# A change to a kernel

A Trainium2 kernel in raw Bass. Each change is traced through the code before it is run; then its result is given, and at the end why.

## The inputs

The reference program's inputs, by name, type and shape:

~~~text
x: float32 [1250, 512]
src: int32 [20000]
dst: int32 [20000]
L0_gnn_W: float32 [512, 512]
L0_gnn_a: float32 [1024, 1]
L0_gnn_base_w: float32 [512, 512]
L0_gnn_spline_w: float32 [512, 512, 8]
L1_gnn_W: float32 [3, 512, 512]
L1_gnn_b: float32 [3, 512]
L1_gnn_gamma: float32 [3, 512]
L1_gnn_beta: float32 [3, 512]
~~~

## The kernel

This version passes the check below. Parts that the changes do not touch are left out, as marked.

~~~python
from contextlib import ExitStack
import concourse.bass as bass
from concourse import mybir
F32 = mybir.dt.float32
F32R = mybir.dt.float32r
F16 = mybir.dt.float16
I32 = mybir.dt.int32
ALU = mybir.AluOpType
ACT = mybir.ActivationFunctionType
AX = mybir.AxisListType.X
P = 128
N = 1250
D = 512
E = 20000
LAYERS = 3
NT = -(-N // P)
NP = NT * P
DC = D // P
NG = 3
G = 418
NGP = NG * G
TAIL = N - (NT - 1) * P
LASTG = N - (NG - 1) * G
SUB = 16
STEPS = NP // SUB
WIN = 4
GRP = 4
GROUPS = STEPS // GRP
VIS = GRP * WIN
MOV = NT * SUB
CP = 80
CHUNKS = 2 * CP
SLOTS = STEPS * WIN
# ... lines 34 to 36 left out
BUFS = 3
SPAN = 256
LOTS = CHUNKS // VIS
SPL = 8
KB = SPL + 1
BLK = DC * D
INV_STEP = 2.5
LEAK = 0.2
EPS = 1e-5
PAIR = 2
UNITS = KB * DC // PAIR
HALVES = DC // PAIR
TWINS = SPL // 2
TURNS = TWINS * HALVES
RING = 6
# ... lines 52 to 58 stand in the diff
def build(nc, x, xT, src_flat, dst_flat, WT, a_c, wk, gwT, gvec, outT):
    c16_dram = nc.dram_tensor("c16_scratch", (P, NT, NP), F16, kind="Internal").ap()
    x1_dram = nc.dram_tensor("x1_scratch", (D, N), F32, kind="Internal").ap()
    with ExitStack() as ctx:
        def sem(name):
            return ctx.enter_context(nc.semaphore(name))
        base = 16512
        used = {}
        def at(name, col, shape, dt):
            size = 1
            for s in shape:
                size *= s
            size = size * (2 if dt == F16 else 4)
            used[name] = (col, col + -(-size // 4))
            return nc.alloc_sbuf_tensor_at(name, [P, *shape], dt, offset=base + 4 * col)
        Z1, Z2, Z3, Z4, Z5 = 0, 12800, 31232, 36352, 50432
        CT = at("CT", Z1, [NT, NP], F16)
        C16 = at("C16", Z1 + 6400, [NT, NP], F16)
        Wt = at("Wt", Z1, [DC, D], F32)
        AB = at("AB", Z1 + 2048, [2 * DC, P], F32)
        JSQ = at("JSQ", Z1 + 3072, [BLK], F16)
        JST = at("JST", Z1 + 4096, [2, D], F16)
        XT = at("XT", Z1, [DC, NGP], F32)
# ... lines 82 to 88 stand in the diff
        C9 = at("C9", Z2 + 12288, [NP], F16)
        GWf = at("GWf", Z4 + 11520, [DC, D], F32)
        GWL = at("GWL", Z2 + 16384, [DC, D], F32R)
        XR = at("XR", Z2, [DC, NGP], F32)
        hx = at("hx", Z3, [NT, D], F32)
        EX = at("EX", Z1 + 11424, [3, G], F32)
        AGG = at("AGG", Z3, [DC, NGP], F32)
        Z = at("Z", Z3, [DC, NGP], F32)
        hH = at("hH", Z4, [NT, D], F16)
        hL = at("hL", Z4 + 2560, [NT, D], F16)
        OR = at("OR", Z4 + 5120, [BUFS, VIS, P], F16)
# ... lines 100 to 111 stand in the diff
        kr, ka, kb = kx[:, 0:3, :], kx[:, 3:5, :], kx[:, 5:7, :]
        ks2 = [at("ks0", Z1 + 11424, [UC], F32), at("ks1", Z1 + 5024, [UC], F32)]
        kh2 = at("kh", Z4 + 5856, [2, 2, UC], F16)
        kh = [kh2[:, 0, :, :], kh2[:, 1, :, :]]
        km = at("km", Z4 + 8368, [UC], F16)
        BHL = at("BHL", Z1 + 6400, [RING, 2, PAIR, G], F16)
        sq2 = at("sq2", Z4, [2, DC, G], F32)
        lnx = at("lnx", Z4 + 2 * DC * G, [2, G], F32)
        lnp = at("lnp", Z4 + 2 * DC * G + 840, [G], F32)
# ... lines 121 to 126 left out
        def small(name, shape, dt=F32):
# ... lines 128 to 131 left out
        ones = small("ones", [P])
        ident16 = small("ident16", [P], F16)
        ones16 = small("ones16", [P], F16)
# ... lines 135 to 143 left out
        tiny = small("tiny", [2])
        mv = small("mv", [3, NT])
        lnr = small("lnr", [2, NT])
        st = small("st", [2, NT])
        mx = small("mx", [6, NT])
        tb = small("tb", [2])
        wss = small("wss", [KB])
        wsc = small("wsc", [4])
        dvc = small("dvc", [NT])
# ... lines 153 to 157 left out
        RDN = small("RDN", [G])
        dvb_at = z5[0]
        dvb = small("dvb", [NP])
# ... lines 161 to 169 left out
        kwin = at("kwin", Z4 + 2560, [SLOTS, FAN], F16)
        rwin = at("rwin", Z4 + 3200, [SLOTS, FAN], F16)
        Sel = at("Sel", Z4 + 3840, [2, SLOTS], F16)
        dF = at("dF", Z4 + 4160, [2, P + 1], F32)
        low_i = at("low_i", Z4 + 4424, [2, P], I32)
        row_i = at("row_i", Z4 + 4680, [2, P], I32)
        BF = at("BF", Z4 + 4936, [2, STEPS + 1], F16)
        w_i = at("w_i", Z1 + 6400, [2, P], I32)
        j_i = at("j_i", Z1 + 6656, [2, P], I32)
# ... lines 179 to 185 stand in the diff
        pads_set = sem("pads_set")
        consts_set = sem("consts_set")
        consts2_set = sem("consts2_set")
# ... lines 189 to 210 left out
        g_kcur = sem("g_kcur")
        g_copied = sem("g_copied")
        sub_counted = sem("sub_counted")
# ... lines 214 to 220 stand in the diff
        degs_done = sem("degs_done")
        degs_out = sem("degs_out")
        ln_rowstd = sem("ln_rowstd")
        dvb_set = sem("dvb_set")
# ... lines 225 to 227 left out
        ln_sqadded = sem("ln_sqadded")
        dv_spread = sem("dv_spread")
        ln_std = sem("ln_std")
# ... lines 231 to 243 stand in the diff
        pq_cols = sem("pq_cols")
        t_cols = sem("t_cols")
        counts_final = sem("counts_final")
        pq_set = sem("pq_set")
# ... lines 248 to 251 left out
        att_low = sem("att_low")
        agg_unit = sem("agg_unit")
        agg_out = sem("agg_out")
        rden_set = sem("rden_set")
        xpad_set = sem("xpad_set")
        sumsq_set = sem("sumsq_set")
        sumsq_done = sem("sumsq_done")
        wscale_set = sem("wscale_set")
        wk_high = sem("wk_high")
        wk_low = sem("wk_low")
        c16_out = sem("c16_out")
        c16_in = sem("c16_in")
        den_out = sem("den_out")
# ... lines 265 to 305 left out
        def fanned(index, n):
            return bass.AP(index.tensor, index.offset, [index.ap[0], index.ap[1], [0, n // FAN], [1, FAN]])
        def down(col):
# ... lines 309 to 314 stand in the diff
            return WK0[:, u, :, :] if u < 2 else WKh[:, u - 2, :, :]
        def raw_weights(u):
            return WKf[:, u // 2, u % 2 * (BLK // 2):(u % 2 + 1) * (BLK // 2)]
# ... lines 318 to 331 left out
        def _(sp):
# ... lines 333 to 338 left out
            sp.dma_start(hx[:, 0:NT - 1, :], x[0:(NT - 1) * P, :].rearrange("(t p) d -> p t d", p=P)).then_inc(x_in, 16)
            sp.dma_start(hx[0:TAIL, NT - 1, :], x[(NT - 1) * P:N, :]).then_inc(x_in, 16)
            sp.dma_start(Wt[:, :, :], WT.rearrange("(c p) d -> p c d", p=P)).then_inc(att_in, 16)
            for i in range(KB):
                if i >= 1:
                    sp.wait_ge(wk_in, 16 * i)
                sp.dma_start(WKf[:, i, :].rearrange("p (c o) -> p c o", c=DC),
                             wk[i * D:(i + 1) * D, :].rearrange("(c p) o -> p c o", p=P)).then_inc(wk_in, 16)
# ... lines 347 to 352 left out
            for l in range(LAYERS):
# ... lines 354 to 358 left out
                if l == 0:
                    sp.wait_ge(k_used, NG * UNITS + RING)
                    sp.wait_ge(c16_out, 16)
                    sp.dma_start(C16[:, 0:NT - 1, :], c16_dram[:, 0:NT - 1, :]).then_inc(c16_in, 16)
# ... lines 363 to 373 left out
        def _(pool):
            nc.gpsimd.memset(hx[:, NT - 1, :], 0.0).then_inc(pads_set, 1)
# ... lines 376 to 386 left out
            pool.drain()
            nc.gpsimd.affine_select(out=ident[:, :], in_=ident[:, :], compare_op=ALU.not_equal, fill=1.0, base=0,
                                    pattern=[[-1, P]], channel_multiplier=1)
            pool.drain()
# ... lines 391 to 400 stand in the diff
                pool.wait_ge(gw_high, l + 1)
                nc.gpsimd.tensor_tensor(GWL[:, :, :], GWf[:, :, :], GWH[:, :, :].bitcast(F32), ALU.subtract
                                        ).then_inc(gw_low, 1)
            pool.wait_ge(wk_low, 2 * KB)
            split_weights(0)
            pool.wait_ge(k_used, NG * UNITS + RING)
            nc.gpsimd.memset(XH[:, :, NGP:NP].bitcast(F32), 0.0).then_inc(xpads_zero, 1)
            nc.gpsimd.memset(XL[:, :, NGP:NP].bitcast(F32), 0.0).then_inc(xpads_zero, 1)
            for t in range(NT):
                pool.wait_ge(cf_copied, t + 1)
                d = CF[:, t, t * P:(t + 1) * P]
                nc.gpsimd.tensor_tensor(d, d.bitcast(F32), ident[:, :], ALU.add).then_inc(cf_set, 1)
# ... lines 413 to 416 left out
        def _(act):
            act.wait_ge(keys_done, 1)
            for k0, k1 in ((0, VIS), (VIS, SLOTS)):
                nc.scalar.copy(kwin[:, k0:k1, :], wide(bank[:, 5, k0:k1], FAN)).then_inc(kwin_set, 1)
            def copy_group(n):
                act.wait_ge(sub_counted, n + 1)
# ... lines 423 to 425 left out
                nc.scalar.copy(dst, src).then_inc(sub_copied, 1)
            def statistics(t):
# ... lines 428 to 430 left out
                act.drain()
                nc.scalar.mul(mv[:, 1, t:t + 2], mv[:, 0, t:t + 2], -1.0 / D)
                act.drain()
                for i in range(2):
                    nc.scalar.activation(JST[:, i, :], hx[:, t + i, :], ACT.Square, bias=mv[:, 1, t + i:t + i + 1],
                                         accum_out=mv[:, 2, t + i:t + i + 1])
                act.drain()
            def activations(t):
                act.wait_ge(ln_rows, 1)
                for i in (t, t + 1):
                    nc.scalar.activation(hx[:, i, :], hx[:, i, :], ACT.Relu, bias=lnr[:, 1, i:i + 1],
                                         scale=lnr[:, 0, i:i + 1]).then_inc(h_rows, 1)
            def rounded(t):
                act.wait_ge(h_rows, t + 1)
                nc.scalar.copy(hH[:, t, :], hx[:, t, :]).then_inc(h_high, 1)
            def sum_squares(i, out):
                act.wait_ge(wk_in, 16 * (i + 1))
                if i >= 1:
                    act.wait_ge(squares, i)
                nc.scalar.activation(out[:, :], WKf[:, i, :], ACT.Square, accum_out=wss[:, i:i + 1]).then_inc(squares, 1)
            for n in range(GROUPS):
# ... lines 452 to 454 left out
                if n == 10:
                    nc.scalar.activation(lnr[:, 0, :], mv[:, 2, :], ACT.Sqrt, bias=tiny[:, 1:2], scale=1.0 / D
# ... lines 457 to 463 stand in the diff
                    for t in range((n - 18) * 5, (n - 17) * 5):
                        rounded(t)
                if n in EARLY_SQUARES:
                    sum_squares(EARLY_SQUARES.index(n), JSQ)
# ... lines 468 to 506 stand in the diff
                if n + 1 < NG * NT:
# ... lines 508 to 519 stand in the diff
            def as_half(ap):
                return ap.rearrange("p (c n) -> p c n", c=PAIR)
            def middle(n):
# ... lines 523 to 525 left out
                nc.scalar.activation(as_half(kr[:, n % 3, :]), agg_half(g, h), ACT.Abs, bias=cen[:, j:j + 1],
                                     scale=INV_STEP).then_inc(k_far, 1)
            def nearest(n):
                act.wait_ge(k_far, n + 1)
                nc.scalar.activation(kr[:, n % 3, :], kr[:, n % 3, :], ACT.Abs, bias=cen[:, 4:5]).then_inc(k_near, 1)
# ... lines 531 to 550 left out
            def silu_of(g, h):
                act.wait_ge(agg_out, (g + 1) * DC)
                scratch_free(silu_item(g, h))
                nc.scalar.activation(as_half(ks(silu_item(g, h))[:, :]), agg_half(g, h), ACT.Silu).then_inc(k_silu, 1)
            def silu_high(g, h):
                act.wait_ge(k_silu, g * HALVES + h + 1)
                act.wait_ge(k_used, silu_unit(g, h) + 1)
                nc.scalar.copy(BHL[:, silu_unit(g, h) % RING, 0, :, :], as_half(ks(silu_item(g, h))[:, :])
                               ).then_inc(k_high, 1)
            def turn_high(n):
                act.wait_ge(k_val, n + 1)
                if n >= 2:
                    act.wait_ge(k_lower, n - 1)
                nc.scalar.copy(kh[n % 2][:, 0, :], ks(turn_item(n))[:, :]).then_inc(k_high, 1)
# ... lines 565 to 594 stand in the diff
                    silu_of(2, 0)
                    turn_high(n - 1)
# ... lines 597 to 613 left out
            def deviation(g):
# ... lines 615 to 617 left out
                nc.scalar.activation(rst[:, g % 2, :], bank[:, 6 + g % 2, 0:G], ACT.Sqrt, bias=tiny[:, 1:2],
                                     scale=1.0 / D).then_inc(ln_std, 1)
# ... lines 620 to 679 left out
        def _(dve):
# ... lines 681 to 730 left out
            def order_check():
# ... lines 732 to 734 left out
                V.tensor_scalar(flat2(jrise[0:CP, :, :]), flat2(drise[0:CP, :, :]), 0.0, None, ALU.is_lt, ALU.add,
                                accum_out=flag[0:CP, 0:1])
                V.tensor_tensor(rises[0:1, :], bank[0:1, 4, 1:STEPS + 1], rises[0:1, :], ALU.subtract)
                dve.drain()
                V.tensor_scalar(rises[0:1, :], rises[0:1, :], float(WIN - 1), None, ALU.is_gt, ALU.add,
                                accum_out=flag[0:1, 1:2]).then_inc(rises_set, 1)
# ... lines 741 to 762 left out
            with dve.If(bad > 0):
                dve.wait_ge(sub_copied, GROUPS)
# ... lines 765 to 767 left out
                dve.drain()
                with dve.Fori(0, GROUPS) as n:
                    for w in range(GRP):
                        dve.drain()
                        V.tensor_scalar(kcur[:, :, :], wide(kall[:, :], FAN), koff[:, bass.ds(n * GRP + w, 1)], None,
                                        ALU.subtract).then_inc(g_kcur, 1)
# ... lines 774 to 779 left out
                    for w in range(GRP):
                        ins = V.tensor_copy(C16[:, :, bass.ds(n * (GRP * SUB) + w * SUB, SUB)],
                                            bank[:, w // 2, w % 2 * SPAN:w % 2 * SPAN + MOV].rearrange(
                                                "p (j d) -> p j d", d=SUB))
# ... lines 784 to 824 stand in the diff
                dve.wait_ge(masked, SETS[i][1])
                V.tensor_tensor(mx[:, 0, t], mx[:, 0, t], mx[:, 1, t], ALU.add)
                dve.drain()
                V.scalar_tensor_tensor(mx[:, 1, t], mx[:, 0, t], LEAK, mx[:, 0, t], ALU.mult, ALU.max)
                dve.drain()
# ... lines 830 to 836 stand in the diff
                columns(i)
            dve.wait_ge(c16_out, 16)
            dve.wait_ge(tposed_out, 2 * NT)
            def attention_sum(n):
                g, j = divmod(n, NT)
                dve.wait_ge(pq_set, g + 1)
                if n >= 3:
                    dve.wait_ge(att_low, n - 2)
                cols = slice(g * G, (g + 1) * G)
                V.scalar_tensor_tensor(EX[:, n % 3, :], PQ[:, 0, cols], mx[:, 4, j:j + 1], PQ[:, 1, cols], ALU.add, ALU.max
                                       ).then_inc(att_sum, 1)
            def attention_low(n):
# ... lines 849 to 855 stand in the diff
                V.scalar_tensor_tensor(EX[:, n % 3, :], EX[:, n % 3, :], 2.0, CT[:, j, g * G:(g + 1) * G], ALU.min, ALU.mult
# ... lines 857 to 863 stand in the diff
                V.tensor_scalar(wsi[:, 1:2], wsi[:, 0:1], 125, None, ALU.subtract)
                dve.drain()
                V.tensor_scalar(wsi[:, 0:1], wsi[:, 1:2], 1, None, ALU.arith_shift_right)
                dve.drain()
                V.tensor_scalar(wsi[:, 1:2], wsi[:, 0:1], -1, 141, ALU.mult, ALU.add)
                dve.drain()
                V.tensor_scalar(wsc[:, 0:1].bitcast(I32), wsi[:, 1:2], 23, None, ALU.arith_shift_left).then_inc(wscale_set, 1)
                dve.wait_ge(wscale_set, 1)
                V.reciprocal(wsc[:, 1:2], wsc[:, 0:1])
            def denominators(g):
                u = (DC + 1) * g
# ... lines 875 to 888 stand in the diff
                V.scalar_tensor_tensor(weights(m)[:, 1, :], raw_weights(m), wsc[:, 0:1], weights(m)[:, 0, :],
                                       ALU.mult, ALU.subtract).then_inc(wk_low, 1)
            def flat(ap):
                return ap.rearrange("p c n -> p (c n)")
            def cube_outer(n, i):
                dve.wait_ge(k_sq, n + 1)
                V.tensor_tensor(ks(i)[:, :], ka[:, n % 2, :], ks(i)[:, :], ALU.mult)
            def cube_inner(n):
                V.tensor_tensor(kb[:, n % 2, :], kr[:, n % 3, :], kb[:, n % 2, :], ALU.mult).then_inc(k_cube, 1)
            def spline(n, i):
                dve.wait_ge(k_cube, n + 1)
                V.tensor_tensor(ks(i)[:, :], ks(i)[:, :], kb[:, n % 2, :], ALU.subtract).then_inc(k_val, 1)
# ... lines 901 to 905 left out
            def silu_low(g, h):
                i = silu_item(g, h)
                dve.wait_ge(k_high, i + 1)
                slot = BHL[:, silu_unit(g, h) % RING, :, :, :]
                V.tensor_tensor(flat(slot[:, 1, :, :]), ks(i)[:, :], flat(slot[:, 0, :, :]), ALU.subtract).then_inc(k_low, 1)
            def turn_low(n):
                i = turn_item(n)
                dve.wait_ge(k_high, i + 1)
                V.tensor_tensor(kh[n % 2][:, 1, :], ks(i)[:, :], kh[n % 2][:, 0, :], ALU.subtract).then_inc(k_low, 1)
            def both(u):
                return BHL[:, u % RING, :, :, :].rearrange("p i c n -> p i (c n)")
            def upper(n):
# ... lines 918 to 921 left out
                mask = bass.AP(km[:, :].tensor, km[:, :].offset, [km[:, :].ap[0], [0, 2], km[:, :].ap[1]])
                V.tensor_tensor(both(u), kh[n % 2], mask, ALU.mult).then_inc(k_upper, 1)
            def lower(n):
# ... lines 925 to 927 left out
                V.tensor_tensor(both(u + 1), kh[n % 2], both(u), ALU.subtract).then_inc(k_lower, 1)
            def copied(g):
# ... lines 930 to 932 left out
                for c in range(DC):
                    xc = XT[:, c, g * G:(g + 1) * G]
                    ins = V.scalar_tensor_tensor(xc, bank[:, 4 * (g % 2) + c, 0:G], wsc[:, 1:2], xc, ALU.mult, ALU.add)
                ins.then_inc(kan_copied, 1)
            attention_sum(0)
# ... lines 938 to 952 stand in the diff
                    aggregated(0, 1)
# ... lines 954 to 959 stand in the diff
                if n == 24:
                    aggregated(1, 1)
                    aggregated(1, 2)
# ... lines 963 to 985 stand in the diff
                if n == 2 * TURNS:
                    above(n - 1)
# ... lines 988 to 990 left out
                    silu_low(2, 0)
# ... lines 992 to 1012 left out
            def chunk_sum(out, src, done):
                V.tensor_tensor(out, src[:, 0, :], src[:, 1, :], ALU.add)
                V.tensor_tensor(lnp[:, :], src[:, 2, :], src[:, 3, :], ALU.add)
                dve.drain()
# ... lines 1017 to 1022 left out
            def centered(g):
                dve.wait_ge(ln_sum, g + 1)
                for c in range(DC):
                    ins = V.scalar_tensor_tensor(AGG[:, c, g * G:(g + 1) * G], bank[:, 4 + g % 2, 0:G], -1.0 / D,
# ... lines 1027 to 1115 left out
        def _(pe):
# ... lines 1117 to 1133 left out
            def spread(b0, cols, t0, t1):
                for i in range(t1 - t0):
                    ins = mm(bank[:, b0 + i // 4, (i % 4) * P:(i % 4 + 1) * P], down(cols[:, t0 + i:t0 + i + 1]), ident[:, :],
                             start=True, stop=True)
                return ins
            def count(b0, w, buf, v0, n, first, last):
                out = bank[:, b0 + w // 2, w % 2 * SPAN:w % 2 * SPAN + MOV]
                for v in range(n):
                    ins = mm(out, OR[:, buf, v0 + v, :], OM[:, buf, v0 + v, :], start=(first and v == 0),
                             stop=(last and v == n - 1))
                return ins
            def weight_rows(i):
# ... lines 1146 to 1150 left out
                ins = mm(bank[:, 6 + k, :], AB[:, i, :], Wt[:, c, :], start=(c == 0), stop=(c == DC - 1))
                if i == 2 * DC - 1:
                    ins.then_inc(wa_spread, 1)
            for n in range(GROUPS):
                pe.wait_ge(onehots, n + 1)
                if n >= 2:
                    pe.wait_ge(sub_copied, n - 1)
                for w in range(GRP):
                    ins = count(2 * (n % 2), w, n % BUFS, w * WIN, WIN, True, True)
                ins.then_inc(sub_counted, 1)
                if n == 2:
                    pe.wait_ge(kwin_set, 2)
                    pe.wait_ge(rises_set, 1)
                    mm(bank[0:1, 5, 0:1], ones[0:CP, 0:1], flag[0:CP, 0:1], start=True, stop=True).then_inc(rises_done, 1)
# ... lines 1165 to 1168 left out
            with pe.If(bad > 0):
                pe.wait_ge(sub_copied, GROUPS)
                for h in range(2):
# ... lines 1172 to 1174 left out
                    ins = mm(bank[:, 4, CHUNKS + c0:CHUNKS + c0 + CP], r16[0:CP, h, :], ident16[0:CP, 0:CP],
                             start=True, stop=True)
                ins.then_inc(g_keys, 1)
                with pe.Fori(0, GROUPS) as n:
                    pe.wait_ge(g_copied, n + 1)
                    for w in range(GRP):
                        for i in range(LOTS):
                            pe.wait_ge(g_onehots, n * (GRP * LOTS) + (w * LOTS + i + 1))
                            count(0, w, i % 2, 0, VIS, i == 0, i == LOTS - 1).then_inc(g_onehots_used, 1)
# ... lines 1184 to 1213 stand in the diff
                    pe.wait_ge(pq_set, i)
                spread(6, mx[:, 2, :], *SETS[i])
# ... lines 1216 to 1260 stand in the diff
                    pe.wait_ge(ln_dev, g - 1)
                mm(bank[:, 4 + g % 2, 0:G], ones[:, :], lnx[:, g % 2, :], start=True, stop=True).then_inc(ln_sum, 1)
            def variances(g):
# ... lines 1264 to 1266 left out
                mm(bank[:, 6 + g % 2, 0:G], ones[:, :], LNQ[g % 2], start=True, stop=True).then_inc(ln_var, 1)
            def unit(g, u, v):
                for o in range(DC):
                    for q in range(PAIR):
                        wcol = q * D + o * P
                        wh, wl = (weights(u)[:, i, wcol:wcol + P] for i in range(2))
                        bh, bl = (BHL[:, v % RING, i, q, :] for i in range(2))
                        for i, (lhs, rhs) in enumerate(((wh, bh), (wh, bl), (wl, bh))):
                            ins = mm(bank[:, 4 * (g % 2) + o, 0:G], lhs, rhs, start=(u == 0 and q == 0 and i == 0),
                                     stop=(u == UNITS - 1 and q == PAIR - 1 and i == 2))
                ins.then_inc(k_used, 1)
            def silu_units(g):
                for h in range(HALVES):
# ... lines 1280 to 1286 stand in the diff
            silu_units(1)
            for g in range(NG):
                if g == 2:
                    pe.wait_ge(kan_copied, g)
                    silu_units(2)
                for t in range(TURNS):
                    n, u = g * TURNS + t, HALVES + 2 * t
                    pe.wait_ge(k_upper, n + 1)
                    if g == 0:
                        pe.wait_ge(wk_low, u + 1)
                    unit(g, u, turn_unit(n))
                    pe.wait_ge(k_lower, n + 1)
                    if g == 0:
                        pe.wait_ge(wk_low, u + 2)
# ... lines 1301 to 1310 left out
            def feature(t, c):
                xh, xl = (X[:, c, t * P:(t + 1) * P] for X in (XH, XL))
                for i, (lhs, rhs) in enumerate(((xh, GWH), (xh, GWL), (xl, GWH))):
                    ins = mm(bank[:, t % YB, :], lhs, rhs[:, c, :], start=(c == 0 and i == 0),
                             stop=(c == DC - 1 and i == 2))
                if c == DC - 1:
                    ins.then_inc(y_done, 1)
# ... lines 1318 to 1382 left out
~~~

## The check

Each version is built for the chip and then run in the instruction-level simulator with its race detector on. The run must end, and the outputs must be finite and agree with the reference within bounds. A version can fail by a data race, a semaphore race, a deadlock, NaN or inf, wrong values, a read of memory that it has not written, or a refusal by the build. The simulator fills memory that was never written with NaN and refuses most reads of bytes that still belong to an earlier tile.

## Change 1, to the kernel above

~~~diff
--- before.py
+++ after.py
@@ -52,7 +52,11 @@
 EARLY = 2
 YB = 4
 EARLY_SQUARES = (6, 8, 11)
+LATE_SQUARES = (1, 3, 5, 7)
 LASTS = 3
+MASKS = 6
+BOUND = 1.02
+FIRST_HALF = 15
 SETS = ((0, 4), (4, 7), (7, 10))
 LATE = 10
 LATE_TURN = (0, 1, 2, 3, 4, 5, 5, 6)
@@ -82,7 +86,7 @@
         CF = at("CF", Z1, [NT, NP], F32R)
         WKf = at("WKf", Z2, [KB, BLK], F32)
         WKh = at("WKh", Z2, [2 * KB - 2, 2, BLK // 2], F16)
-        WK0 = at("WK0", Z4 + 11520, [2, 2, BLK // 2], F16)
+        WK0 = at("WK0", Z4 + 9304, [2, 2, BLK // 2], F16)
         GWH = at("GWH", Z2, [DC, D], F32R)
         XH = at("XH", Z2 + 2048, [DC, NP], F32R)
         XL = at("XL", Z2 + 7168, [DC, NP], F32R)
@@ -100,12 +104,12 @@
         OM = at("OM", Z4 + 8192, [BUFS, VIS, MOV], F16)
         drise = at("drise", Z4 + 12032, [2, P], F32)
         jrise = at("jrise", Z4 + 12288, [2, P], F32)
-        JSQ2 = at("JSQ2", Z4 + 6656, [BLK], F16)
-        AL = at("AL", Z4 + 5120, [NT, NP], F16)
-        U = at("U", Z4 + 7680, [NP], F32)
-        SCR = at("SCR", Z4 + 8960, [NP], F32)
-        MSK = at("MSK", Z4 + 10240, [2, NP], F16)
-        WAB = at("WAB", Z4 + 12800, [2, D], F32)
+        MSK = at("MSK", Z4 + 5120, [MASKS, NP], F16)
+        JH = at("JH", Z4 + 8960, [NT, D], F16)
+        SCR = at("SCR", Z4 + 8960, [2, NP], F16)
+        AL12 = at("AL12", Z4 + 5120, [NG - 1, NT, G], F16)
+        AL0 = at("AL0", Z4 + 9304, [NT, G], F16)
+        JSQ3 = at("JSQ3", Z1 + 6400, [BLK], F16)
         PQ = at("PQ", Z4 + 11520, [2, NP], F32)
         UC = PAIR * G
         kx = at("kx", Z4, [7, UC], F32)
@@ -179,7 +183,6 @@
         kall = at("kall", Z4 + 3840, [CHUNKS], F32)
         rall = at("rall", Z4 + 4000, [CHUNKS, FAN], F16)
         kcur = at("kcur", Z4 + 4320, [CHUNKS, FAN], F16)
-        JH = at("JH", Z4 + 2560, [NT, D], F16)
         bank = ctx.enter_context(nc.psum_tensor("bank", [P, 8, 512], F32))
         LNQ = [lnq[:, :], lnq1[:, :]]
         bank16 = bank[:, :, :].rearrange("p b c -> p (b c)").bitcast(F16).rearrange("p (b c) -> p b c", b=8)
@@ -214,7 +217,7 @@
         sub_copied = sem("sub_copied")
         a_in = sem("a_in")
         ab_set = sem("ab_set")
-        t_scale = sem("t_scale")
+        t_bound = sem("t_bound")
         tposed = sem("tposed")
         tposed_out = sem("tposed_out")
         squares = sem("squares")
@@ -231,13 +234,11 @@
         bn_var = sem("bn_var")
         bn_std = sem("bn_std")
         wa_spread = sem("wa_spread")
-        wa_set = sem("wa_set")
         ln_rows = sem("ln_rows")
         h_rows = sem("h_rows")
         h_high = sem("h_high")
         h_low = sem("h_low")
         t_spread = sem("t_spread")
-        t_used = sem("t_used")
         mask_set = sem("mask_set")
         masked = sem("masked")
         pq_spread = sem("pq_spread")
@@ -309,6 +310,10 @@
             return bass.AP(col.tensor, col.offset, [col.ap[0], [0, P]])
         def fours(onehot):
             return onehot.rearrange("p k (a b) -> p k a b", b=FAN)
+        def low_weights(g):
+            return AL0 if g == 0 else AL12[:, g - 1, :, :]
+        def att_bank(g, k):
+            return (3, 4, 0)[g] if k == 0 else 4 * ((g + 1) % 2) + k - 1
         def twin(n):
             return n // TURNS, TWINS - 1 - n % TURNS // HALVES, n % HALVES
         def weights(u):
@@ -391,10 +396,24 @@
             nc.gpsimd.tensor_copy(ident16[:, :], ident[:, :]).then_inc(consts_set, 1)
             pool.wait_ge(a_in, 16)
             nc.gpsimd.tensor_copy(AB[:, :, :], wide(acol[:, :], P)).then_inc(ab_set, 1)
-            pool.wait_ge(mask_set, 1)
-            for t in range(NT):
+            pool.wait_ge(counts_final, 1)
+            pool.wait_ge(sub_copied, GROUPS)
+            def mask(s):
+                if s >= MASKS:
+                    pool.wait_ge(masked, s - MASKS + 1)
+                nc.gpsimd.tensor_scalar(MSK[:, s % MASKS, :], C16[:, s, :], 1.0, None, ALU.min).then_inc(mask_set, 1)
+            def feature_rest(t):
                 pool.wait_ge(h_high, t + 1)
                 nc.gpsimd.tensor_tensor(hL[:, t, :], hx[:, t, :], hH[:, t, :], ALU.subtract).then_inc(h_low, 1)
+            for s in range(MASKS):
+                mask(s)
+            for t in range(4):
+                feature_rest(t)
+            for s in range(MASKS, NT):
+                mask(s)
+                feature_rest(s - 2)
+            for t in range(NT - 2, NT):
+                feature_rest(t)
             pool.wait_ge(agg_unit, (DC + 1) * NG)
             nc.gpsimd.memset(XT[:, :, N:NGP], 0.0).then_inc(xpad_set, 1)
             def split_weights(l):
@@ -457,7 +476,10 @@
                                          ).then_inc(ln_rowstd, 1)
                 if n == 12:
                     act.wait_ge(wa_spread, 1)
-                    nc.scalar.copy(WAB[:, :, :], bank[:, 6:8, :]).then_inc(wa_set, 1)
+                    nc.scalar.activation(JST[:, 0, :], bank[:, 7, :], ACT.Square, accum_out=tb[:, 0:1])
+                    act.drain()
+                    nc.scalar.activation(tb[:, 1:2], tb[:, 0:1], ACT.Sqrt, bias=tiny[:, 0:1], scale=BOUND * D
+                                         ).then_inc(t_bound, 1)
                 if 13 <= n < 13 + NT // 2:
                     activations(2 * (n - 13))
                 if n >= 13 + NT // 2:
@@ -468,39 +490,37 @@
             def transposed(t):
                 for b in range(2):
                     act.wait_ge(tposed, 2 * t + b + 1)
-                    nc.scalar.copy(CT[:, t, 5 * b * P:5 * (b + 1) * P], bank16[:, 4 + 2 * (t % 2) + b, 0:5 * P]
+                    nc.scalar.copy(CT[:, t, 5 * b * P:5 * (b + 1) * P], bank16[:, 4 + b, 0:5 * P]
                                    ).then_inc(tposed_out, 1)
-            for t in range(5):
-                transposed(t)
+            transposed(0)
             act.wait_ge(degs_done, 1)
             nc.scalar.activation(dvc[:, :], bank[:, 3, 0:NT], ACT.Sqrt, bias=1.0).then_inc(degs_out, 1)
-            act.wait_ge(t_spread, 1)
-            act.wait_ge(t_scale, 1)
-            nc.scalar.activation(U[:, :], bank[:, 0:3, :].rearrange("p b c -> p (b c)")[:, 0:NP], ACT.Identity,
-                                 bias=tb[:, 1:2]).then_inc(t_used, 1)
-            for t in range(5, NT):
+            sum_squares(3, JSQ)
+            sum_squares(4, JSQ)
+            act.wait_ge(squares, 5)
+            for t in range(1, NT):
                 transposed(t)
             def attention_rows(i):
                 t0, t1 = SETS[i]
                 act.wait_ge(pq_spread, i + 1)
                 nc.scalar.copy(PQ[:, 0, t0 * P:t1 * P], bank[:, 6, 0:(t1 - t0) * P])
                 nc.scalar.copy(PQ[:, 1, t0 * P:t1 * P], bank[:, 7, 0:(t1 - t0) * P]).then_inc(pq_set, 1)
-            sum_squares(3, JSQ2)
-            sum_squares(4, JSQ2)
+            nc.scalar.activation(mv[:, 0, 0:1], tiny[:, 0:1], ACT.Exp)
+            attention_rows(0)
             act.wait_ge(dv_spread, 1)
-            nc.scalar.copy(dvb[:, :], bank[:, 0:3, :].rearrange("p b c -> p (b c)")[:, 0:NP]).then_inc(dvb_set, 1)
-            attention_rows(0)
-            sum_squares(5, JSQ2)
-            sum_squares(6, JSQ2)
+            nc.scalar.copy(dvb[:, :], bank[:, 3:6, :].rearrange("p b c -> p (b c)")[:, 0:NP]).then_inc(dvb_set, 1)
             attention_rows(1)
-            sum_squares(7, JSQ2)
-            sum_squares(8, JSQ2)
-            nc.scalar.activation(mv[:, 0, 0:1], tiny[:, 0:1], ACT.Exp)
             attention_rows(2)
             def exponentials(n):
                 act.wait_ge(att_sum, n + 1)
                 nc.scalar.activation(EX[:, n % 3, :], EX[:, n % 3, :], ACT.Exp, bias=mx[:, 5, n % NT:n % NT + 1]
                                      ).then_inc(exps, 1)
+            def weights_high(u):
+                act.wait_ge(wscale_set, 1)
+                act.wait_ge(agg_unit, DC + 1)
+                if u >= 2:
+                    act.wait_ge(wk_low, u - 1)
+                nc.scalar.mul(weights(u)[:, 0, :], raw_weights(u), wsc[:, 0:1]).then_inc(wk_high, 1)
             exponentials(0)
             for n in range(NG * NT):
                 g, j = divmod(n, NT)
@@ -508,12 +528,10 @@
                     exponentials(n + 1)
                 act.wait_ge(att_f32, n + 1)
                 nc.scalar.copy(CT[:, j, g * G:(g + 1) * G], EX[:, n % 3, :]).then_inc(att_high, 1)
-            def weights_high(u):
-                act.wait_ge(wscale_set, 1)
-                act.wait_ge(att_low, NG * NT)
-                if u >= 2:
-                    act.wait_ge(wk_low, u - 1)
-                nc.scalar.mul(weights(u)[:, 0, :], raw_weights(u), wsc[:, 0:1]).then_inc(wk_high, 1)
+                if n in LATE_SQUARES:
+                    sum_squares(5 + LATE_SQUARES.index(n), JSQ3)
+                if FIRST_HALF <= n < FIRST_HALF + LATE:
+                    weights_high(n - FIRST_HALF)
             nc.scalar.activation(mv[:, 1, 0:1], tiny[:, 0:1], ACT.Silu)
             def agg_half(g, h):
                 return AGG[:, PAIR * h:PAIR * h + PAIR, g * G:(g + 1) * G]
@@ -565,30 +583,19 @@
             act.wait_ge(c16_out, 16)
             act.wait_ge(att_low, NG * NT)
             silu_of(0, 0)
-            weights_high(0)
-            weights_high(1)
             silu_high(0, 0)
-            weights_high(2)
             silu_of(0, 1)
-            weights_high(3)
             silu_high(0, 1)
-            weights_high(4)
             silu_of(1, 0)
-            weights_high(5)
             silu_high(1, 0)
-            weights_high(6)
             silu_of(1, 1)
-            weights_high(7)
             silu_high(1, 1)
             act.wait_ge(agg_unit, (DC + 1) * NG)
-            act.wait_ge(agg_out, DC)
             middle(0)
             middle(1)
             nearest(0)
             nearest(1)
             clipped(0)
-            weights_high(8)
-            weights_high(9)
             for n in range(NG * TURNS):
                 i = turn_item(n)
                 if n == 2 * TURNS:
@@ -784,41 +791,31 @@
                     ins.then_inc(g_copied, 1)
                 dve.wait_ge(g_copied, 1 + GROUPS)
             V.memset(junk[:, 0:1], 0.0).then_inc(counts_final, 1)
-            dve.wait_ge(wa_set, 1)
+            dve.wait_ge(wa_spread, 1)
             dve.drain()
             def projections(k, t0, t1):
                 for t in range(t0, t1):
                     dve.wait_ge(h_rows, t + 1)
-                    V.tensor_tensor_reduce(out=JH[:, t, :], in0=hx[:, t, :], in1=WAB[:, k, :], scale=1.0, scalar=0.0,
+                    V.tensor_tensor_reduce(out=JH[:, t, :], in0=hx[:, t, :], in1=bank[:, 6 + k, :], scale=1.0, scalar=0.0,
                                            op0=ALU.mult, op1=ALU.add, accum_out=st[:, k, t:t + 1])
                 dve.drain()
             projections(1, 0, NT)
-            V.tensor_scalar(mx[:, 5, :], st[:, 1, :], LEAK, None, ALU.mult).then_inc(t_cols, 1)
+            dve.wait_ge(t_bound, 1)
+            V.tensor_scalar(mx[:, 3, :], st[:, 1, :], tb[:, 1:2], None, ALU.add).then_inc(t_cols, 1)
+            V.tensor_scalar(mx[:, 5, :], st[:, 1, :], LEAK, None, ALU.mult)
             dve.drain()
             V.tensor_tensor(mx[:, 4, :], st[:, 1, :], mx[:, 5, :], ALU.subtract)
-            projections(0, 0, 6)
-            dve.wait_ge(t_spread, 1)
-            trow = bank[:, 0:3, :].rearrange("p b c -> p (b c)")[:, 0:NP]
-            V.tensor_reduce(tb[:, 0:1], trow, AX, ALU.max, apply_absolute_value=True)
-            dve.drain()
-            V.tensor_scalar(tb[:, 1:2], tb[:, 0:1], 2.0, 1e-30, ALU.mult, ALU.add).then_inc(t_scale, 1)
-            projections(0, 6, NT)
+            projections(0, 0, NT)
             V.tensor_scalar(mx[:, 1, :], st[:, 0, :], tb[:, 1:2], None, ALU.subtract)
             dve.wait_ge(degs_out, 1)
             V.reciprocal(dvc[:, :], dvc[:, :]).then_inc(dvc_set, 1)
-            dve.wait_ge(t_used, 1)
-            dve.wait_ge(sub_copied, GROUPS)
-            def mask(s):
+            dve.wait_ge(t_spread, 1)
+            trow = bank[:, 0:3, :].rearrange("p b c -> p (b c)")[:, 0:NP]
+            def largest(s):
                 if s >= 2:
                     dve.wait_ge(masked, s - 1)
-                V.tensor_scalar(MSK[:, s % 2, :], C16[:, s, :], 1.0, None, ALU.min).then_inc(mask_set, 1)
-            def largest(s):
-                if s + 1 < NT:
-                    mask(s + 1)
-                else:
-                    dve.wait_ge(masked, s)
                 dve.wait_ge(mask_set, s + 1)
-                V.tensor_tensor_reduce(out=SCR[:, :], in0=MSK[:, s % 2, :], in1=U[:, :], scale=1.0, scalar=0.0,
+                V.tensor_tensor_reduce(out=SCR[:, s % 2, :], in0=MSK[:, s % MASKS, :], in1=trow, scale=1.0, scalar=0.0,
                                        op0=ALU.mult, op1=ALU.max, accum_out=mx[:, 0, s:s + 1]).then_inc(masked, 1)
             def columns(i):
                 t = slice(*SETS[i])
@@ -830,7 +827,6 @@
                 V.tensor_tensor(mx[:, 2, t], st[:, 0, t], mx[:, 1, t], ALU.subtract)
                 V.scalar_tensor_tensor(mx[:, 3, t], st[:, 0, t], LEAK, mx[:, 1, t], ALU.mult, ALU.subtract
                                        ).then_inc(pq_cols, 1)
-            mask(0)
             for i in range(NG):
                 for t in range(*SETS[i]):
                     largest(t)
@@ -849,7 +845,7 @@
                 g, j = divmod(n, NT)
                 dve.wait_ge(att_high, n + 1)
                 cols = slice(g * G, (g + 1) * G)
-                V.tensor_tensor(AL[:, j, cols], EX[:, n % 3, :], CT[:, j, cols], ALU.subtract).then_inc(att_low, 1)
+                V.tensor_tensor(low_weights(g)[:, j, :], EX[:, n % 3, :], CT[:, j, cols], ALU.subtract).then_inc(att_low, 1)
             def attention_f32(n):
                 g, j = divmod(n, NT)
                 dve.wait_ge(exps, n + 1)
@@ -857,7 +853,7 @@
                                        ).then_inc(att_f32, 1)
             def weight_scale():
                 dve.wait_ge(sumsq_done, 1)
-                V.tensor_scalar(wsc[:, 1:2], bank[:, 5, 0:1], 1e-30, None, ALU.add)
+                V.tensor_scalar(wsc[:, 1:2], bank[:, 2, 0:1], 1e-30, None, ALU.add)
                 dve.drain()
                 V.tensor_scalar(wsi[:, 0:1], wsc[:, 1:2].bitcast(I32), 23, None, ALU.arith_shift_right)
                 dve.drain()
@@ -875,14 +871,14 @@
                 dve.wait_ge(agg_unit, u + 1)
                 if g >= 1:
                     dve.wait_ge(agg_out, DC * g)
-                V.tensor_scalar(RDN[:, :], bank[:, u % 8, 0:G], 1e-30, None, ALU.max).then_inc(den_out, 1)
+                V.tensor_scalar(RDN[:, :], bank[:, att_bank(g, 0), 0:G], 1e-30, None, ALU.max).then_inc(den_out, 1)
                 dve.wait_ge(den_out, g + 1)
                 V.reciprocal(RDN[:, :], RDN[:, :]).then_inc(rden_set, 1)
             def aggregated(g, c):
                 u = (DC + 1) * g + 1 + c
                 dve.wait_ge(rden_set, g + 1)
                 dve.wait_ge(agg_unit, u + 1)
-                V.tensor_tensor(AGG[:, c, g * G:(g + 1) * G], bank[:, u % 8, 0:G], RDN[:, :], ALU.mult
+                V.tensor_tensor(AGG[:, c, g * G:(g + 1) * G], bank[:, att_bank(g, 1 + c), 0:G], RDN[:, :], ALU.mult
                                 ).then_inc(agg_out, 1)
             def weights_low(m):
                 dve.wait_ge(wk_high, m + 1)
@@ -938,15 +934,14 @@
             for n in range(NG * NT):
                 if n + 1 < NG * NT:
                     attention_sum(n + 1)
-                if n == 3:
-                    dve.wait_ge(squares, KB)
-                    V.tensor_reduce(wsc[:, 0:1], wss[:, :], AX, ALU.add).then_inc(sumsq_set, 1)
                 if n >= 1:
                     attention_low(n - 1)
                 attention_f32(n)
                 if n == 9:
+                    dve.wait_ge(squares, KB)
+                    V.tensor_reduce(wsc[:, 0:1], wss[:, :], AX, ALU.add).then_inc(sumsq_set, 1)
+                if n == 12:
                     weight_scale()
-                if n == 12:
                     denominators(0)
                     aggregated(0, 0)
                 if n == 13:
@@ -954,6 +949,8 @@
                     aggregated(0, 2)
                 if n == 14:
                     aggregated(0, 3)
+                if FIRST_HALF <= n < FIRST_HALF + LATE:
+                    weights_low(n - FIRST_HALF)
                 if n == 23:
                     denominators(1)
                     aggregated(1, 0)
@@ -963,23 +960,13 @@
                 if n == 25:
                     aggregated(1, 3)
             attention_low(NG * NT - 1)
-            weights_low(0)
-            weights_low(1)
             silu_low(0, 0)
-            weights_low(2)
-            weights_low(3)
             silu_low(0, 1)
-            weights_low(4)
-            weights_low(5)
             denominators(2)
             silu_low(1, 0)
+            silu_low(1, 1)
             for c in range(DC):
                 aggregated(2, c)
-            weights_low(6)
-            weights_low(7)
-            silu_low(1, 1)
-            weights_low(8)
-            weights_low(9)
             for n in range(NG * TURNS):
                 i = turn_item(n)
                 fresh = n in (0, 2 * TURNS)
@@ -1184,30 +1171,28 @@
                 pe.wait_ge(g_copied, 1 + GROUPS)
             pe.wait_ge(sub_copied, GROUPS)
             pe.wait_ge(consts_set, 2)
-            pe.wait_ge(wa_set, 1)
-            def degrees(t0, t1):
-                for t in range(t0, t1):
+            def degrees():
+                for t in range(NT):
                     for s in range(NT):
                         ins = mm(bank[:, 3, t:t + 1], C16[:, s, t * P:(t + 1) * P], ones16[:, 0:1], start=(s == 0),
                                  stop=(s == NT - 1))
-                return ins
+                ins.then_inc(degs_done, 1)
             for t in range(NT):
                 for b in range(2):
-                    if t >= 2:
-                        pe.wait_ge(tposed_out, 2 * t + b - 3)
+                    if t >= 1:
+                        pe.wait_ge(tposed_out, 2 * t + b - 1)
                     for s in range(5):
-                        ins = nc.tensor.transpose(bank16[:, 4 + 2 * (t % 2) + b, s * P:(s + 1) * P],
+                        ins = nc.tensor.transpose(bank16[:, 4 + b, s * P:(s + 1) * P],
                                                   C16[:, 5 * b + s, t * P:(t + 1) * P], ident16[:, :])
                     ins.then_inc(tposed, 1)
-                if t == 1:
-                    degrees(0, NT).then_inc(degs_done, 1)
-                if t == 2:
+                if t == 0:
+                    degrees()
                     pe.wait_ge(t_cols, 1)
-                    spread(0, st[:, 1, :], 0, NT).then_inc(t_spread, 1)
+                    spread(0, mx[:, 3, :], 0, NT).then_inc(t_spread, 1)
             pe.wait_ge(dvc_set, 1)
-            pe.wait_ge(t_used, 1)
-            spread(0, dvc, 0, NT).then_inc(dv_spread, 1)
+            pe.wait_ge(degs_out, 1)
             pe.wait_ge(tposed_out, 2 * NT)
+            spread(3, dvc, 0, NT).then_inc(dv_spread, 1)
             for i in range(NG):
                 pe.wait_ge(pq_cols, i + 1)
                 if i >= 1:
@@ -1216,45 +1201,47 @@
                 spread(7, mx[:, 3, :], *SETS[i]).then_inc(pq_spread, 1)
             def attend(g, k, j):
                 cols = slice(g * G, (g + 1) * G)
+                hi, lo = CT[:, j, cols], low_weights(g)[:, j, :]
                 if k == 0:
-                    parts = [(ones16[:, :], CT), (ones16[:, :], AL)]
+                    parts = [(ones16[:, :], hi), (ones16[:, :], lo)]
                 else:
                     fh, fl = (h[:, j, (k - 1) * P:k * P] for h in (hH, hL))
-                    parts = [(fh, CT), (fh, AL), (fl, CT)]
+                    parts = [(fh, hi), (fh, lo), (fl, hi)]
                 for i, (lhs, m) in enumerate(parts):
-                    ins = mm(bank[:, ((DC + 1) * g + k) % 8, 0:G], lhs, m[:, j, cols],
+                    ins = mm(bank[:, att_bank(g, k), 0:G], lhs, m,
                              start=(j == 0 and i == 0), stop=(j == NT - 1 and i == len(parts) - 1))
                 if j == NT - 1:
                     ins.then_inc(agg_unit, 1)
             pe.wait_ge(dvb_set, 1)
-            pe.wait_ge(degs_out, 1)
+            pe.wait_ge(pq_set, NG)
             for g in range(NG):
                 if g == 1:
-                    pe.wait_ge(pq_set, NG)
+                    pe.wait_ge(wscale_set, 1)
                 for j in range(NT - LASTS):
                     pe.wait_ge(att_low, g * NT + j + 1)
                     if g == 0:
                         pe.wait_ge(h_low, j + 1)
-                    for k in range(DC + 1):
-                        if g >= 1 and j == 0:
-                            u = (DC + 1) * g + k - 8
-                            if u >= 0:
-                                pg, pk = divmod(u, DC + 1)
-                                if pk == 0:
-                                    pe.wait_ge(den_out, pg + 1)
-                                else:
-                                    pe.wait_ge(agg_out, DC * pg + pk)
+                    for k in (*range(1, DC + 1), 0):
+                        if j == 0:
+                            if g == 1 and k == DC:
+                                pe.wait_ge(den_out, 1)
+                            if g == 1 and k == 0:
+                                pe.wait_ge(agg_out, 1)
+                            if g == 2 and k >= 1:
+                                pe.wait_ge(agg_out, k)
+                                pe.wait_ge(den_out, 2)
+                            if g == 2 and k == 0:
+                                pe.wait_ge(agg_out, DC + 1)
                         attend(g, k, j)
-                    if g == 0 and j == 4:
-                        pe.wait_ge(sumsq_set, 1)
-                        mm(bank[:, 5, 0:1], ones[:, :], wsc[:, 0:1], start=True, stop=True).then_inc(sumsq_done, 1)
                 if g == 0:
-                    pe.wait_ge(wscale_set, 1)
                     pe.wait_ge(h_low, NT)
                 for k in range(DC + 1):
                     for j in range(NT - LASTS, NT):
                         pe.wait_ge(att_low, g * NT + j + 1)
                         attend(g, k, j)
+                    if g == 0 and k == 1:
+                        pe.wait_ge(sumsq_set, 1)
+                        mm(bank[:, 2, 0:1], ones[:, :], wsc[:, 0:1], start=True, stop=True).then_inc(sumsq_done, 1)
             def means(g):
                 pe.wait_ge(ln_added, g + 1)
                 if g >= 2:
@@ -1280,7 +1267,7 @@
                     pe.wait_ge(k_low, silu_item(g, h) + 1)
                     unit(g, h, silu_unit(g, h))
             pe.wait_ge(den_out, NG)
-            pe.wait_ge(agg_out, 2 * DC + 1)
+            pe.wait_ge(agg_out, 2 * DC)
             pe.wait_ge(wk_low, HALVES)
             silu_units(0)
             pe.wait_ge(agg_out, NG * DC)
~~~

### Trace

1. Hunks in order.
   - Constants: LATE_SQUARES, MASKS=6, BOUND, FIRST_HALF=15.
   - WK0 moves to Z4+9304.
   - MSK (6 slots), JH, SCR, AL12, AL0 and JSQ3 are placed; U, AL, WAB and JSQ2 go, and JH leaves Z4+2560.
   - Semaphores: t_bound replaces t_scale; wa_set and t_used go.
   - Helpers low_weights and att_bank are added.
   - Pool now makes the masks and interleaves hL.
   - ACT: bound from bank 7, transposes through banks 4 and 5, squares and weights_high inside the attention loop.
   - DVE: projections read banks 6 and 7; the scale and mask code goes, with the waits t_used and sub_copied; AL and bank indices change; weights_low moves into the loop.
   - PE: degrees, t spread, dv spread to banks 3-5, attend order, sumsq in bank 2, agg_out 2*DC.

2. Sizes in words from Z4: OR 5120-8192, OM 8192-12032 (1280 per buffer), MSK 5120-8960, JH 8960-11520, SCR 8960-10240, AL12 5120-9300, AL0 9304-11394, WK0 9304-11352, PQ 11520-14080. From Z1: JSQ3 6400-7424 over C16, EX 11424-12678 over C16.

3. Bound: bank 7 holds the spread row; Square with accum_out, drain, then Sqrt of 1.02·512·sum gives tb[:,1]. A normalised row has norm at most about sqrt(512), so t+tb is nonnegative; subtracting tb in mx[:,1] undoes it. `dve.wait_ge(t_bound, 1)` precedes the read. ACT and DVE both read bank 7, but DVE first waits for h_rows, whose increments follow the drained ACT instruction at n=12. No bank conflict there.

4. mx[:,3]: written by DVE, t_cols, spread by PE, t_spread. `columns` rewrites it only after `dve.wait_ge(t_spread, 1)`. tensor_tensor_reduce has one PSUM input (bank 6+k or trow), which the Vector engine allows.

5. Pool masks: `counts_final` and `sub_copied, GROUPS` precede the first MSK write over OR/OM and the first hL write. mask(6) waits masked 1, mask(9) waits masked 4; largest(s) waits mask_set s+1. feature_rest waits only on h_high, which ACT issues earlier. No cycle, and C16 has been copied.

6. Does JH also get protection from the counting matmuls? OM is read by PE in `count(2 * (n % 2), w, n % BUFS, ...)`. GROUPS=80/4=20, so group 18 reads buffer 0 (8192-9472) and group 19 buffer 1 (9472-10752). JH[0] is 8960-9216, JH[1] 9216-9472, both in buffer 0; JH[2] to JH[6] lie in buffer 1. The writer is DVE in `projections(1, 0, NT)`.

7. Waits on DVE before JH[0], as printed: `dve.wait_ge(wa_spread, 1)`, a drain, `dve.wait_ge(h_rows, 1)`. ACT waits for wa_spread at its n=12, so it says nothing of groups 18 and 19. h_rows 1 and 2 come from `activations(0)` at ACT n=13; h_rows 10 from n=17. With copies in loop order that orders about groups 13 to 17, not 18 or 19. A drain empties the Vector pipe only.

8. Could onehot production imply it? Refilling buffer 1 for group 19 requires group 16 finished, that is sub_counted 17; it cannot imply group 18 or 19 counted, since 19 has only just been handed over. `dve.wait_ge(sub_copied, GROUPS)` is printed inside `dve.If(bad > 0)`, thus only on the fallback path; the unconditional one, after the projections, is removed. Pool's own wait on sub_copied after counts_final is a further sign that counts_final does not carry it. The end of the DVE counting loop and lines 741 to 762 are left out.

9. Was the old JH safe? It lay at Z4+2560-5120, over kwin, rwin and index scratch, not over OM, so it needed no wait on the counts. The old MSK and SCR over OM came after the removed wait. The move therefore creates a new overlap without a printed wait: DVE writes against PE reads of OM.

10. Squares and transposes: JSQ (Z1+3072-4096) overlaps CT rows 4 to 6; `act.wait_ge(squares, 5)` precedes transposed(1), and CT[0] is clear of JSQ. PE transpose t=1, b=0 waits tposed_out 1, t=9, b=1 waits 18. JSQ3 over C16 is written at ACT n=1, after att_f32, which DVE issues after c16_out 16 and tposed_out 20; the masks were consumed before. That closes by those waits.

11. Banks: g0 uses 3 (k=0) and 4-7; g1 uses 4 and 0-3; g2 uses 0 and 4-7. Bank 3-5 dvb: dvb_set; 6-7: pq_set NG. g1 k=4 takes bank 3 after den_out 1; k=0 takes bank 4 after agg_out 1. g2 k=1 takes bank 4 after agg_out 1 and den_out 2; k=0 takes bank 0 after agg_out 5. sumsq bank 2 is read before wscale_set, which PE awaits at g=1. silu_units(0) on banks 0-3 has den_out 3 and agg_out 8.

12. Deadlock: squares 9 arrives at ACT n=7, DVE needs it at n=9; sumsq_done needs att_low 10, which DVE gives at n=10, before weight_scale at n=12. weights_high(0) at ACT n=15 needs agg_unit 5 and wscale, both reachable. weights_low(0) on DVE n=15 needs wk_high 1, after att_f32 16, already issued. weights_high(9) needs wk_low 8, given by DVE n=22. No cycle.

13. WK0 over AL0: agg_unit 5 means all g0 matmuls have ended. WKh[u-2] replaces raw half u-2; wk_low u-1 guards it. AL12 over MSK/SCR: DVE itself read MSK and wrote SCR, and `columns` waits for masked 10 before the first AL12 write. All ordered.

14. Weighing: everything but JH closes on a printed line. JH[0] to JH[6] against the matmuls of groups 18 and 19 has no printed ordering; an unseen wait in lines 681 to 730 or 741 to 762 could close it. The forecast is a data race in SBUF, with that reservation.

Verdict before the run: it fails with a data race (chance of passing: 42 in 100).

### Result

The version failed with a data race.

~~~text
RaceCondition: Single-core race (core 0)
WRITE(JH_78) without proper synchronization with prior op READ(OM_74) which is PE instruction #316, but this WRITE is only synchronized with PE instructions through #290.
Prior Instruction I-3352 :  PE Matmult out=[dt.float32@bank_set+512:[[4096, 128], [1, 160]]] in=[dt.float16@OM_74_set+1440:[[7680, 128], [1, 160]], dt.float16@OR_73_set+1152:[[6144, 128], [1, 128]]] start_tensor_calc=False stop_tensor_calc=False tile_size=(128, 128) tile_position=(0, 0) 
Current Instruction I-1733 : DVE TENSOR_TENSOR_REDUCE wait:S[h_rows]>=1 out=[dt.float16@JH_78_set:[[5120, 128], [1, 512]], dt.float32@st_114_set+10:[[20, 128], [1, 1]]] in=[dt.float32@hx_67_set:[[5120, 128], [1, 512]], dt.float32@bank_set+3584:[[4096, 128], [1, 512]], 0, 1] isa_opcode=174 verify=True op_name=TENSOR_TENSOR_REDUCE rd1_en=True subdim=0 shape=CustomDveShape.TTSS imm2=0.0 row=1 perf_max=0 stateful=False 
~~~

## Trying a fix

Steps 6 to 8 and 14 found this: JH_78 is `JH[:, 0, :]`, and matmul #316 reads OM_74 buffer 0, slot 9, matching group 18 at w=2. DVE must wait for all copied groups before `projections(1, 0, NT)`, which covers every projection.

~~~diff
--- before.py
+++ after.py
@@ -793,4 +793,5 @@
             V.memset(junk[:, 0:1], 0.0).then_inc(counts_final, 1)
             dve.wait_ge(wa_spread, 1)
+            dve.wait_ge(sub_copied, GROUPS)
             dve.drain()
             def projections(k, t0, t1):
~~~

Copy 20 follows `sub_counted` 20, which the last counting matmul raises, so all OM reads precede the first JH write. The copies need only one-hot tiles and normalised rows that DVE has already issued, so no cycle appears. No space changes. The remaining risk is a second fault hidden until now, in the moved masks, the reused banks or the left-out lines; the printed waits appear to close those. Chance of passing: 83 in 100.

The patched version passed the check.

The run confirms that the wait removes the race and lets the check finish; the patched version was not run on a chip. It cures the fault, but gives up any overlap of the projections with the last counts and copies; `sub_counted` 20 would order the OM reads without waiting for the copies. The forecast's "normalised rows that DVE has already issued" is loose: ACT writes the rows in `activations`, after `ln_rows`, whose increment is in left-out lines. The ACT loop that holds the copies also waits on `wa_spread` and `wk_in`. None of these printed waits is for something that DVE does after the added wait, and the run ended.

## Why change 1 failed

In the passing kernel `JH` lay at `Z4 + 2560`, off `OM`, so its writes needed no wait on the counts. The unconditional `sub_copied, GROUPS` wait stood after the projections, where it protected `MSK` and `SCR`, which did lie over `OM`. Change 1 puts `JH` over `OM`, and nothing orders the write of `JH[0]` on DVE after the reads of the same bytes by the matmuls of group 18 on PE. The rule comes from the message and the Trainium skill's page "Trainium Architecture — The Big Picture": engines run in parallel unless a semaphore orders them. A chip could count from overwritten one-hots; not run.

The trace in hindsight. The forecast was right, and by the right cause. Steps 6 to 9 decided it. Step 6 stops at `JH[6]`: `JH[7]` to `JH[9]`, words 10752 to 11520, lie in buffer 2, which group 17 reads, and `h_rows` 8, on which the write of `JH[7]` waits, comes from ACT at n=16. The patched version's wait covers them too. Step 8 rested partly on the left-out one-hot production. The reservation in step 14 about an unseen wait is settled: none orders the named pair. The patched version's pass agrees with the closings in steps 10 to 13, whose lines it leaves unchanged, though no run tested them one by one.

To carry over. When a scratch output is moved onto a buffer another engine reads, find what orders that reader's last use of those bytes before the first write in the new place, be it one wait or a chain through a third engine, and see whether the change removed or postponed part of it.
